# A change to a kernel

A Trainium2 kernel in Tile. Each change is traced through the code before it is run; then its result is given, and at the end why.

## The inputs

The reference program's inputs, by name, type and shape:

~~~text
x: float32 [2, 128, 64, 64]
L0_conv_gn_w: float32 [128]
L0_conv_gn_b: float32 [128]
L0_conv_w_qkv: float32 [384, 128]
L0_conv_b_qkv: float32 [384]
L0_conv_w_proj: float32 [128, 128]
L0_conv_b_proj: float32 [128]
L1_ffn_sigma: float32 [16]
L1_ffn_phi: float32 [4096, 16]
L1_ffn_M_u: float32 [4, 3, 128, 128]
L1_ffn_M_phi_plus: float32 [4, 16, 128, 128]
L1_ffn_M_phi_minus: float32 [4, 16, 128, 128]
L1_ffn_log_weights: float32 [4]
L1_ffn_gumbel: float32 [4]
~~~

## The kernel

This version passes the check below. Parts that the changes do not touch are left out, as marked.

~~~python
from contextlib import ExitStack
import numpy as np
import concourse.bacc as bacc
import concourse.bass as bass
import concourse.tile as tile
from concourse import mybir
from concourse._compat import with_exitstack
from concourse.bass_utils import run_bass_kernel_spmd
from concourse.masks import make_identity
F32 = mybir.dt.float32
F16 = mybir.dt.float16
F32R = mybir.dt.float32r
# ... lines 13 to 16 left out
P = 128
B, C, HH, WW = 2, 128, 64, 64
L = HH * WW
NH = 4
CH = C // NH
NT = L // P
NQ = L // 512
# ... lines 24 to 33 left out
BP = NI // 2
# ... lines 35 to 39 left out
WC = 4
NCH = NW // WC
NB = 2
BQ = NI // 4
NF16 = 160
NCH16 = 10
NS = NF16 // NCH16 // 2
HS = NS // 2
NDQ = 2 * BQ
PARTS = (107, 107, 106)
# ... lines 50 to 56 left out
NV = 3
# ... lines 58 to 65 left out
def conv_attn_hybrid(ctx: ExitStack, tc: tile.TileContext, io):
# ... lines 67 to 88 left out
    def pool(stack, name, bufs=1, **kw):
# ... lines 90 to 93 left out
    def chain(*parts):
        for p in parts:
            yield from p
# ... lines 97 to 164 left out
    def layer0(tok, px, last, side, beside_last):
        with ExitStack() as l0:
# ... lines 167 to 296 left out
            def divide(b, h, c, accs, wait):
# ... lines 298 to 301 left out
                parts = [accs[CH * n : CH * n + CH, :] for n in range(NV)]
# ... lines 303 to 332 left out
            beside = chain(steps, to_tokens(0, tok, xn, bank))
# ... lines 334 to 341 left out
            def close(b, h, i, acc):
                nonlocal done, accs
                c, half = divmod(i, 2)
# ... lines 345 to 356 left out
            for n, (b, pr) in enumerate(units):
                if n + 1 < len(units):
                    nxt = units[n + 1]
                    if nxt[1] == 0:
# ... lines 361 to 363 left out
                        beside = chain(beside, norm, after[3])
                    else:
                        after = prepare(*nxt, xn)
                        beside = chain(beside, after[3])
                else:
                    beside = beside_last(lambda n: p2.tile([P, NQ, 512], F32, tag=("qs", "ks")[n], name=f"stage{n}"), p2)
# ... lines 370 to 373 left out
                for g, i, m in order:
# ... lines 375 to 385 left out
                    for k, t in enumerate(tiles):
                        product(
                            ps[:, k, :],
                            ks[:, g, bass.ts(t, P)],
                            qs[:, g, bass.ts(i, 512)],
# ... lines 391 to 394 left out
                    own = slice(0, len(tiles))
# ... lines 396 to 400 left out
                    if m in (BESIDE if n + 1 < len(units) else BESIDE_LAST) and not early:
                        next(beside, None)
                    elif m in DONE:
                        next(done, None)
                if n + 1 < len(units):
                    for _ in beside:
                        pass
                    qs, ks, v, _ = after
                    beside = to_tokens(nxt[0], tok, xn, bank) if nxt[1] == 0 else iter(())
            while pending:
                late()
            for _ in beside:
                pass
            return done
    def layer0_any(tok, px, last, side, beside_last):
        with ExitStack() as l0:
# ... lines 417 to 424 left out
                return psum.tile([P, 2, 512], F32, tag="acc", name=name, bufs=1)[:, 0, :]
# ... lines 426 to 437 left out
            def normed(b):
                steps = group_norm(b, bank, p1, p2, px, False)
                xn = next(steps)
# ... lines 441 to 448 left out
            def keys_values(b, pr, xi):
# ... lines 450 to 452 left out
                def steps():
                    for i in range(NQ):
                        cols = bass.ts(i, 512)
                        t1, pa, tab = rotary_parts(b, pr, 1, i, xi)
                        nc.vector.scalar_tensor_tensor(
                            k[:, cols], pa, bqk[:, 1, pr, 0:1], tab[:, 0, :], ALU.add, ALU.mult
                        )
                        nc.gpsimd.tensor_tensor(k[:, cols], k[:, cols], t1, ALU.add)
# ... lines 461 to 463 left out
                    for i in range(NT // 8):
                        pv = bank(f"pv{u}_{i}").rearrange("p (t g c) -> p t g c", g=2, c=CH)
                        for t in range(8):
                            nc.tensor.matmul(
                                pv[:, t, :, :],
                                xi[:, bass.ts(8 * i + t, P)],
# ... lines 470 to 473 left out
                        nc.vector.tensor_tensor(
# ... lines 475 to 477 left out
                            ALU.add,
# ... lines 479 to 481 left out
            def rotary_parts(b, pr, s, i, xi):
                u = f"{b}_{pr}_{s}_{i}"
                cols = bass.ts(i, 512)
# ... lines 485 to 491 left out
                nc.vector.scalar_tensor_tensor(
                    t1, pb, bqk[:, s, pr, 1:2], tab[:, 1, :], ALU.add, ALU.mult
                )
                return t1, pa, tab
            def queries(b, pr, i, xi):
                cols = bass.ts(i, 512)
                t1, pa, tab = rotary_parts(b, pr, 0, i, xi)
                for g in range(2):
                    rows = slice(64 * g, 64 * g + CH)
                    dst = qz[g][rows, cols]
                    nc.vector.scalar_tensor_tensor(
                        dst, pa[rows, :], bqk[rows, 0, pr, 0:1], tab[rows, 0, :], ALU.add, ALU.mult
                    )
                    nc.gpsimd.tensor_tensor(dst, dst, t1[rows, :], ALU.add)
                    nc.gpsimd.memset(qz[g][64 * g + CH : 64 * g + CH + 1, cols], 0.0)
            def row_maxima(b, pr, k):
                u = f"{b}_{pr}"
                part = p2.tile([P, 2, NT, NQ], F32, tag="part", name=f"part{u}")
                for t in range(NT):
                    for i in range(NQ):
                        for g in range(2):
                            pm = bank(f"pm{u}_{t}_{i}_{g}")
                            nc.tensor.matmul(
                                pm, qz[g][:, bass.ts(t, P)], k[:, bass.ts(i, 512)], start=True, stop=True
                            )
                            nc.vector.reduce_max(part[:, g, t, i : i + 1], pm, axis=AX.X)
                neg = p2.tile([P, 2, NT], F32, tag="neg", name=f"neg{u}")
                nc.vector.tensor_reduce(neg, part, AX.X, ALU.max, negate=True)
# ... lines 520 to 529 left out
            def attend(b, pr, k, v, chunk_read, beside):
                u = f"{b}_{pr}"
                def finish(i, accs):
                    back = bank(f"rec{u}_{i}")
                    ao = p2.tile([2 * CH, 512], F32, tag="ao", name=f"ao{u}_{i}")
                    for g in range(2):
                        row = slice(64 * g + CH, 64 * g + CH + 1)
                        rows = slice(64 * g, 64 * g + CH)
# ... lines 538 to 540 left out
                    for t in range(4):
                        nc.tensor.matmul(po[:, t, :], ao[:, bass.ts(t, P)], wp[:, pr, :], start=True, stop=True)
                    dst = tok[b][:, 4 * i : 4 * i + 4, :]
                    nc.vector.tensor_tensor(dst, po, dst, ALU.add)
# ... lines 545 to 554 left out
                for i in range(NQ):
                    acc = acc_bank(f"acc{u}_{i}")
                    late = None
                    for t in range(NT):
                        ps = pair_bank(f"s{u}_{i}_{t}")
                        for g in range(2):
                            nc.tensor.matmul(
                                ps[:, g, :], k[:, bass.ts(t, P)], qz[g][:, bass.ts(i, 512)], start=True, stop=True
# ... lines 563 to 570 left out
                        if t % 16 == 8:
                            next(beside, None)
# ... lines 573 to 575 left out
                    for g in range(2):
                        rows = slice(64 * g, 64 * g + CH + 1)
                        nc.scalar.copy(accs[rows, :], acc[rows, :])
                        row = slice(64 * g + CH, 64 * g + CH + 1)
# ... lines 580 to 582 left out
            units = [(b, pr) for b in range(B) for pr in range(2)]
# ... lines 584 to 604 left out
    rows = [dram.tile([2, DROWS, NF, C], F32, name=f"rows{b}") for b in range(B)]
    tables16 = dram.tile([2 * NCH16, 2, 2, 2, 4, NDQ, NS, 2 * NK], F16, name="tables16")
    rows16 = [dram.tile([2, 4, BQ, 2 * NF16, 2, C], F16, name=f"rows16_{b}") for b in range(B)]
    base = [dram.tile([C, NI, P], F32, name=f"base{b}") for b in range(B)]
    class LayerStats:
# ... lines 610 to 621 left out
        def close(self, tiles, eps=1e-5):
            own = slice(tiles[0], tiles[-1] + 1)
# ... lines 624 to 630 left out
        def prepare(self, tiles, mask):
            if self.nm is None:
                self.rm, self.nm = (self.p.tile([P, NT], F32, tag=f"l{n}", name=f"l{n}{self.u}", bufs=1) for n in ("rm", "nm"))
            own = slice(tiles[0], tiles[-1] + 1)
# ... lines 635 to 650 left out
    def weighted_sum(dst, src, w, first=lambda i: i):
        first(nc.vector.tensor_scalar(dst, src[:, 0], w[:, 0:1], None, ALU.mult))
        for i in range(1, NBR):
            nc.vector.scalar_tensor_tensor(dst, src[:, i], w[:, i : i + 1], dst, ALU.mult, ALU.add)
# ... lines 655 to 657 left out
    def layers(st, layer0, in_halves):
        psum_a = st.enter_context(ExitStack())
        aside = nc.gpsimd if in_halves else nc.sync
        tokens = [pool(st, f"tok{b}", side="right") for b in range(B)]
        tok = [tokens[b].tile([P, NI, C], F32, tag="t", name=f"tok{b}") for b in range(B)]
# ... lines 663 to 678 left out
        def normalise(b, stats, stage, gate=None):
            for i in range(NQ):
                while gate is not None and gate[0] <= i:
                    yield
                cols = bass.ts(i, 512)
                y = stage(i, 0)
                for t in range(4):
                    stats.normed(y[:, bass.ts(t, P)], 4 * i + t)
# ... lines 687 to 698 left out
                for t in range(4):
                    nc.tensor.transpose(pt[:, bass.ts(t, P)], y[:, bass.ts(t, P)], ident)
# ... lines 701 to 711 left out
        def by_turns(*parts):
            parts = list(parts)
            while parts:
                for part in list(parts):
                    if next(part, parts) is parts:
                        parts.remove(part)
                    else:
                        yield
        def branches16(spare):
# ... lines 721 to 729 left out
            turned = new([P, 4, NF16], "turned")
# ... lines 731 to 740 left out
        def filters16(spare):
# ... lines 742 to 744 left out
            for q in range(4):
                for lines in (slice(0, P), slice(P, NF16)):
                    nw = lines.stop - lines.start
                    tb = both[:nw, n % 2].rearrange("w (s h i x) -> w s h i x", s=2, h=2, i=2)
                    tbr = tb.rearrange("w s h i (o c k) -> w s h i c o k", c=2, k=NK)
                    for c in range(2):
                        ph = side[0](f"ph{n}_{c}")[:nw]
                        left = P * NB - 64 * q
                        for h in range(1 + (left > P)):
                            lags = slice(0, min(P, left - P * h))
                            nc.tensor.matmul(
                                ph,
                                turned[lags, 2 * h + c, lines],
# ... lines 758 to 778 left out
                    first, groups = lines.start // NS, nw // NS
                    for w in range(NS):
# ... lines 781 to 792 left out
        def branch_weights(new):
# ... lines 794 to 797 left out
            tc.keep_in_program_order(nc.vector.tensor_tensor(z, lg[:, 0, :], lg[:, 1, :], ALU.add))
# ... lines 799 to 818 left out
            nc.vector.tensor_tensor(wbr, wbr, soft, ALU.add)
# ... lines 820 to 830 left out
        def combined(raw_of, pm_of, coef):
# ... lines 832 to 840 left out
            for k in range(NK):
# ... lines 842 to 845 left out
                nc.vector.tensor_tensor(own[:, 0, :], pm[:, 0, :], pm[:, 1, :], ALU.add)
# ... lines 847 to 862 left out
        def beside_last(stage, spare=None):
# ... lines 864 to 868 left out
            if in_halves:
                branches16(spare)
                yield from by_turns(chain(normed, filters16(spare)), matrices16(spare))
# ... lines 872 to 882 left out
        def transform(p):
            fw = p.tile([P, NB, 2 * NF16] if in_halves else [P, 4, NF], F32, name="fw", bufs=1)
# ... lines 885 to 909 left out
        def guard(bank):
            n = 2 * NK + B
            pt = bank("spread")
            nc.tensor.transpose(pt[:n, :P], spread, ident)
            col = const.tile([n, 1], F32, name="spread_col")
            nc.vector.reduce_max(col, pt[:n, :P], axis=AX.X)
            yield
            pt = bank("spread_row")
            nc.tensor.matmul(pt[0:1, :n], col, ident[:n, :n], start=True, stop=True)
            ends = const.tile([1, 3], F32, name="spread_ends")
            nc.vector.tensor_reduce(ends[:, 0:1], pt[0:1, :NK], AX.X, ALU.max)
            nc.vector.tensor_reduce(ends[:, 1:2], pt[0:1, :NK], AX.X, ALU.min)
            nc.vector.tensor_reduce(ends[:, 2:3], pt[0:1, NK : 2 * NK], AX.X, ALU.max)
            nc.vector.tensor_scalar(ranges[:, 1 : 1 + B], pt[0:1, 2 * NK : n], 1.0 / MAX_RSTD, None, ALU.mult)
            nc.vector.tensor_scalar(ranges[:, 3:4], ends[:, 0:1], 1.0 / T_MOST, None, ALU.mult)
            nc.vector.tensor_scalar(ranges[:, 4:5], ends[:, 1:2], -1.0, 1.0 + T_LEAST, ALU.mult, ALU.add)
            nc.vector.tensor_scalar(ranges[:, 5:6], ends[:, 2:3], 1.0 / M_MOST, None, ALU.mult)
            nc.vector.tensor_scalar(ranges[:, 6:7], ends[:, 2:3], -1.0, 1.0 + M_LEAST, ALU.mult, ALU.add)
            yield
# ... lines 929 to 963 left out
        def attend(b, p, beside, closed, ready=lambda i: None):
            part = F32R
            den = p.tile([P, NT, NQ], F32, tag="den", name=f"den{b}")
            oT = p.tile([P, NQ, 512], F32, tag="oT", name=f"oT{b}")
            def scores(j, i, e, h):
                ps = psum.tile([P, 2, 512], F32, tag="st", name=f"y{b}_{j}_{i}_{h}")
                for q in range(2):
                    t = 4 * j + 2 * h + q
                    for n, (a, c) in enumerate(((hiT, hiT), (hiT, loT), (loT, hiT))):
                        nc.tensor.matmul(
                            ps[:, q, :],
                            a[0][:, bass.ts(t, P)],
                            c[0][:, bass.ts(i, 512)],
# ... lines 977 to 988 left out
            def turn(j, i, e, u):
                pt = bank(f"eT{b}_{j}_{i}_{u}")
                for t in range(4):
                    nc.tensor.transpose(pt[:, bass.ts(t, P)], e[:, t, bass.ts(u, P)], ident)
                eT = [p.tile([P, 512], part, tag=f"eT{n}", name=f"eT{n}_{b}_{j}_{i}_{u}", bufs=5) for n in range(2)]
# ... lines 994 to 996 left out
            def weigh(acc, first, es, start, stop):
                for t, (e, rest) in enumerate(es):
                    own = bass.ts(first + t, P)
# ... lines 1000 to 1007 left out
            def close(j, acc):
                fin = p.tile([P, 512], F32, tag="fin", name=f"fin{b}_{j}")
                if j:
                    nc.vector.tensor_tensor(fin, acc[:, 0, :], oT[:, j, :], ALU.add)
# ... lines 1012 to 1017 left out
                for t in range(4):
                    nc.tensor.transpose(pt[:, bass.ts(t, P)], fin[:, bass.ts(t, P)], ident)
                for t in range(4):
                    dst = tok[b][:, 4 * j + t, :]
                    nc.vector.scalar_tensor_tensor(
                        dst, pt[:, bass.ts(t, P)], rden[:, t : t + 1], dst, ALU.mult, ALU.add
                    )
                closed(j)
            def sums(j, i, e, eT, acc):
                es = []
                for t in range(4):
                    es.append([p.tile([P, 512], part, tag=f"ep{n}", name=f"ep{n}_{b}_{j}_{i}_{t}", bufs=4) for n in range(2)])
                    (nc.scalar.copy if t % 2 else nc.vector.tensor_copy)(es[t][0], e[:, t, :])
# ... lines 1031 to 1033 left out
                else:
                    weigh(acc[:, 1, :], 4 * j, es, True, True)
                    if j:
                        nc.vector.tensor_tensor(oT[:, i, :], acc[:, 1, :], oT[:, i, :], ALU.add)
# ... lines 1038 to 1045 left out
            for j in range(NQ):
                acc = psum.tile([P, 2, 512], F32, tag="acc", name=f"oacc{b}_{j}", bufs=1)
                for i in range(j, NQ):
# ... lines 1049 to 1052 left out
                    for h in range(2):
# ... lines 1054 to 1056 left out
                        next(beside, None)
                    if late is not None:
                        for _ in sums(*late[:3], eT, late[3]):
                            next(beside, None)
                        next(beside, None)
# ... lines 1062 to 1064 left out
            for _ in beside:
                pass
        def ordered(instruction):
            return tc.keep_in_program_order(instruction)
        STREAM = {(0, 0): 0, (0, 1): 2, (1, 0): 1, (1, 1): 0}
        FIRST = (0, BP + 1, BP)
        STEPS = [(b, ch, half) for b in range(B) for ch in range(NCH16) for half in range(2)]
        if in_halves:
            tables_in, tokens_in = [], []
        def fetch_tokens(n):
            if n >= len(STEPS):
                return
            b, ch, half = STEPS[n]
            row = 2 * C
            for g in range(2):
                own = rows16[b]
                at = NS * (2 * ch + g) + HS * half
                for par in range(2):
                    ordered(
                        nc.gpsimd.dma_start(
                            tokens_in[n % 3][64 * g : 64 * g + 64, par],
                            bass.AP(
                                tensor=own.tensor,
                                offset=own.offset + (par * 4 * BQ * 2 * NF16 + at) * row,
                                ap=[[NF16 * row, 2], [2 * NF16 * row, 4 * BQ], [1, HS * row]],
# ... lines 1090 to 1093 left out
        def fetch_tables(n):
            if n >= B * NCH16:
                return
            row = NS * 2 * NK
            for half, tt in enumerate(tables_in[n % 2]):
                for s in range(2):
                    for g in range(2):
                        own = tables16[2 * (n % NCH16) + g, s, half]
                        ordered(
# ... lines 1103 to 1126 left out
        def attend16(b, p, beside, closed, drain=True):
            den = p.tile([P, NT, NQ], F32, tag="den", name=f"den{b}")
            oT = p.tile([P, NQ, 512], F32, tag="oT", name=f"oT{b}")
            def scores(j, i, pair, h):
                ps = psum.tile([P, 2, 512], F32, tag="st", name=f"y{b}_{j}_{i}_{h}")
                e = p.tile([P, 2, 512], F32, tag="e", name=f"ey{b}_{j}_{i}_{h}", bufs=2)
                for q in range(2):
                    t = 4 * j + 2 * h + q
                    for n, (a, c) in enumerate(((hiT, hiT), (hiT, loT), (loT, hiT))):
                        nc.tensor.matmul(
                            ps[:, q, :],
                            a[0][:, bass.ts(t, P)],
                            c[0][:, bass.ts(i, 512)],
# ... lines 1140 to 1147 left out
                own = slice(2 * h, 2 * h + 2)
                nc.scalar.copy(pair[:, 0, own], e)
# ... lines 1150 to 1157 left out
            def weigh(acc, first, pair, start, stop):
                for t in range(4):
                    own = bass.ts(first + t, P)
# ... lines 1161 to 1168 left out
            def direct(j, i, pair):
                acc = psum.tile([P, 512], F32, tag="acc1", name=f"od{b}_{j}_{i}", bufs=1)
                weigh(acc, 4 * j, lambda m, t: pair[:, m, t, :], True, True)
                if j:
                    nc.vector.tensor_tensor(oT[:, i, :], acc, oT[:, i, :], ALU.add)
                else:
                    nc.vector.tensor_copy(oT[:, i, :], acc)
            def across(j, i, eT, acc):
                weigh(acc, 4 * i, lambda m, u: eT[:, m, :, u, :], i == j + 1, i == NQ - 1)
                for u in range(4):
                    both = p.tile([P, 4, P], F16, tag="both", name=f"both{b}_{j}_{i}_{u}", bufs=1)
                    nc.vector.scalar_tensor_tensor(
# ... lines 1181 to 1185 left out
                        ALU.add,
                        accum_out=den[:, 4 * i + u, j : j + 1],
                    )
            def total(j, acc):
                fin = oT[:, j, :]
                nc.vector.tensor_tensor(fin, acc, fin, ALU.add)
            def close(j):
# ... lines 1193 to 1197 left out
                for t in range(4):
                    nc.tensor.transpose(pt[:, bass.ts(t, P)], fin[:, bass.ts(t, P)], ident)
                for t in range(4):
                    dst = tok[b][:, 4 * j + t, :]
                    nc.vector.scalar_tensor_tensor(
                        dst, pt[:, bass.ts(t, P)], rden[:, t : t + 1], dst, ALU.mult, ALU.add
# ... lines 1204 to 1208 left out
            for n in range(len(order) + LAG):
                if n < len(order):
                    j, i = order[n]
                    pair = p.tile([P, 2, 4, 512], F16, tag="pair", name=f"pair{b}_{j}_{i}", bufs=2)
                    for h in range(2):
                        scores(j, i, pair, h)
                        next(beside, None)
# ... lines 1216 to 1221 left out
                if 0 < n <= len(order):
                    direct(*order[n - 1], pairs.pop(n - 1))
                    next(beside, None)
                if n >= LAG:
# ... lines 1226 to 1235 left out
                    next(beside, None)
            close(whole)
            if drain:
                for _ in beside:
                    pass
        paired = [None]
        def feed(b, p, bank, fw, stats=None, gate=None):
# ... lines 1243 to 1252 left out
            def parts(dst, pf):
                nc.scalar.activation(dst[:, 0], pf, AF.Copy, scale=U_SCALE)
                nc.vector.scalar_tensor_tensor(dst[:, 1], pf, U_SCALE, dst[:, 0], ALU.mult, ALU.subtract)
            def taps(i, uT):
# ... lines 1257 to 1260 left out
                nc.scalar.copy(oc, pt)
# ... lines 1262 to 1267 left out
                nc.vector.tensor_tensor(oc, pa, oc, ALU.add)
# ... lines 1269 to 1276 left out
            for i in range(NQ):
# ... lines 1278 to 1280 left out
                part = i // (NQ // NB)
                if in_halves:
                    stats.prepare(range(4 * i, 4 * i + 4), own_mask[:, part : part + 1])
# ... lines 1284 to 1286 left out
                if in_halves:
                    unr = un.rearrange("j (p r) d -> j r p d", r=2)
                    at = 2 * (i % (NQ // NB))
                    for m, size in enumerate(PARTS):
                        lines = slice(PARTS[0] * m, PARTS[0] * m + size)
                        pfs = [x[:size].rearrange("p (t c) -> p t c", c=C) for x in pair(f"pf{b}_{i}_{m}")]
                        for q, pf in enumerate(pfs):
                            own = slice(64 * q, 64 * q + 64)
                            nc.tensor.matmul(pf, fw[own, part, lines], unr[own], start=True, stop=True)
                        uh = p.tile([PARTS[0], 2, 4, 2, C], F16, tag="uh", name=f"uh{b}_{i}_{m}")[:size]
                        for q, pf in enumerate(pfs):
                            parts(uh[:, q].rearrange("w t h d -> w h t d"), pf)
                            for r in range(2):
                                queue.dma_start(
                                    rows16[b][r, 2 * part + q, at : at + 2, lines].rearrange("t w h d -> w t (h d)"),
# ... lines 1302 to 1304 left out
                else:
                    for c in range(2):
# ... lines 1307 to 1311 left out
                        nc.scalar.copy(uh, pf)
# ... lines 1313 to 1320 left out
                if in_halves:
                    nc.scalar.copy(uT[:, 2:, :], pt)
# ... lines 1323 to 1332 left out
                if in_halves and i % (NQ // NB) == NQ // NB - 1:
                    own = mask[:, P * part : P * part + P]
                    if part == 0:
# ... lines 1336 to 1351 left out
            for c in range(2):
                pf = bank(f"pl{b}_{c}")[:, :C]
                nc.tensor.matmul(pf, fw[:, 2 + c, :], un[:, 3, :], start=True, stop=True)
                nc.scalar.copy(ul[:, c, :], pf)
# ... lines 1356 to 1366 left out
        with ExitStack() as l1:
# ... lines 1368 to 1370 left out
            with ExitStack() as part:
                p = pool(part, "l1_a")
                gate = [0]
                def second_parts(n):
                    if n < NQ and not in_halves:
                        low = p.tile([P, 2, 512], F32, tag="low", name=f"low{n}")
                        nc.sync.dma_start(low, lows[n].rearrange("n p c -> p n c"))
                        copy = nc.vector.tensor_copy(loT[0][:, bass.ts(n, 512)], low[:, 0])
                        if n == 0:
                            tc.keep_in_program_order(copy)
                        nc.vector.tensor_copy(lo[0][:, bass.ts(n, 512)], low[:, 1])
# ... lines 1382 to 1393 left out
                if in_halves:
                    steps = chain(left, rest16(p, stats.steps()), second)
                else:
                    steps = chain(left, stats.steps(), filters(p, fw), matrices(p), second)
                (attend16(0, p1, steps, closed) if in_halves else attend(0, p1, steps, closed, ready))
            right0.close()
            if in_halves:
                early = pool(middle, "early", side="right")
                tables_early = [early.tile([P, 2 * BQ + 1, NS, 2 * NK], F16, name=f"tables_e{n}") for n in range(2)]
# ... lines 1403 to 1412 left out
            with ExitStack() as part:
                p = pool(part, "l1_b", 2)
# ... lines 1415 to 1421 left out
                def closed(j):
                    fed.take(range(4 * j, 4 * j + 4))
                    fed.close(range(4 * j, 4 * j + 4))
                    own = slice(2 * j, 2 * j + 2)
# ... lines 1426 to 1431 left out
                if in_halves:
                    ahead = spaced(first_fetch())
                    feed_1 = feed(1, late_pool, lambda name: banked[0](name), fw, fed, fed_to)
                    beside = chain(feed(0, late_pool, bank, fw), by_turns(ahead, feed_1))
                    attend16(1, p1, beside, closed, drain=False)
# ... lines 1437 to 1441 left out
        pc = pool(st, "ff_psum", space=bass.MemoryType.PSUM)
# ... lines 1443 to 1445 left out
        if in_halves:
            tokens_in.append(pf.tile([P, 2, HS, 2, C], F16, name="tokens2"))
            tables_in.append(
                [px.tile([P, 2 * BQ + 1, NS, 2 * NK], F16, tag=f"b{n}", name=f"tables_b{n}") for n in range(2)]
# ... lines 1450 to 1454 left out
        def two_banks(name):
            pt = pc.tile([P, 2, 512], F32, tag="cv", name=name, bufs=3)
            return [pt[:, q, :] for q in range(2)]
        def one_bank(name):
            if in_halves:
                return two_banks(name)[0]
            return pc.tile([P, 512], F32, tag="bk", name=name)
        def chunk(turn, b, ro, ch, s):
            row = FIRST[STREAM[ro, s]]
            halves = []
            for n in range(2):
                tt, ut = tables_in[n][:, turn], tokens_in[:, n, turn]
                for g in range(4):
                    w0 = NW * g + WC * ch + WC // 2 * n
                    for ci in range(2):
                        part = slice(32 * g + BP * ci, 32 * g + BP * ci + BP)
                        nc.sync.dma_start(
                            tt[part, :, :],
# ... lines 1473 to 1478 left out
                        nc.gpsimd.dma_start(
                            ut[part, :, :], rows[b][ci, row : row + BP, w0 : w0 + WC // 2, :]
# ... lines 1481 to 1490 left out
        def filters_of(tt, own, par, at):
            x = tt[own, 0 : 2 * BQ, at, :]
            lines, (slot, _), (one, size) = x.ap
            return bass.AP(
                tensor=x.tensor,
                offset=x.offset,
                ap=[list(lines), [slot * (BQ + par), 2], [slot, BQ], [one, size]],
            )
        def convolve16(u, half, tables, ut, xs):
            th, tl = tables
            items = [(par, at) for par in range(2) for at in range(HS)]
            for burst in BURSTS:
                pus = []
                for par, at in (items[n] for n in burst):
                    pu = pc.tile([P, 2, 512], F32, tag="cv", name=f"cv{u}_{par}_{at}", bufs=3)
                    for n, (h, tt) in enumerate(((0, th), (1, th), (0, tl))):
                        for g in range(2):
                            own = slice(64 * g, 64 * g + 64)
                            ordered(
                                nc.tensor.matmul(
                                    pu[:, g, :],
                                    ut[own, par, at, h, :],
                                    filters_of(tt, own, par, HS * half + at),
                                    start=(n == 0),
                                    stop=(n == 2),
                                )
                            )
                    pus.append((par, at, pu))
                yield
                for par, at, pu in pus:
                    pur = pu.rearrange("d g (s o k) -> d s k g o", s=2, k=NK)
                    for s in range(2):
                        hi, lo = (
                            x[:, s].rearrange("d k (r w g o) -> d r w k g o", r=2, w=HS, g=2)[:, par ^ s, at] for x in xs
                        )
                        nc.scalar.copy(hi, pur[:, s])
                        nc.vector.tensor_tensor(lo, pur[:, s], hi, ALU.subtract)
                yield
        def mix16(ch, half, xh, xl, acc, ohs):
# ... lines 1530 to 1542 stand in the diff
                pus = []
                for g2 in range(2):
                    pu = pc.tile([P, 2, 512], F32, tag="cv", name=f"cv{u}_{w}_{g2}", bufs=3)
                    for h in range(2):
                        grp = slice(64 * g2 + 32 * h, 64 * g2 + 32 * h + 32)
                        ordered(
                            nc.tensor.matmul(
                                pu[:, h, :], ut[grp, w % 2, :], tt[grp, w % 2, :], start=True, stop=True
                            )
                        )
                    pus.append(pu)
                yield
                for g2, pu in enumerate(pus):
                    at = 128 * w + 64 * g2
                    hi = xh[:, :, at : at + 64].rearrange("d k (h c) -> d k h c", h=2)
                    nc.scalar.copy(hi, pu.rearrange("d h (c k) -> d k h c", k=NK))
                    nc.vector.tensor_tensor(
                        seconds[n % 2][:, :, w, 64 * g2 : 64 * g2 + 64].rearrange("d k (h c) -> d k h c", h=2),
                        pu.rearrange("d h (c k) -> d k h c", k=NK),
                        hi,
                        ALU.subtract,
                    )
        def mix(n, ch, s, xh, acc, oh):
            first = [KQ * w + i if n % 2 == 0 else w + WC * i for w in range(WC) for i in range(KQ)]
            lows = [(mxr[:, k, s, :], seconds[n % 2][:, k]) for k in first]
            firsts = [(m[:, k, s, :], xh[:, k, :]) for k in range(NK) for m in (mxl, mxr)]
            order, at = [], 0
            for w in range(WC):
                own = lows[: 2 * KQ] if w == 0 else lows[KQ * (w + 1) : KQ * (w + 2)]
                more = 3 * KQ - len(own)
                order.append(own + firsts[at : at + more])
                at += more
            for w, products in enumerate(order):
                for i, (m, x) in enumerate(products):
                    ordered(
                        nc.tensor.matmul(
                            acc,
# ... lines 1580 to 1582 left out
                            stop=(s == 1 and w == WC - 1 and i == len(products) - 1),
# ... lines 1584 to 1587 left out
            if s == 1:
                (nc.scalar.copy if ch % 2 else nc.vector.tensor_copy)(oh[:, bass.ts(ch, 512)], acc)
            yield
        def back16(b, ro, oh, outs, p, gw, chunks):
            ohr = oh.rearrange("e (q w) -> e q w", q=BQ)
# ... lines 1593 to 1595 left out
            def load_had(q2):
                if begin and q2 < BQ // 2:
                    hads.append(p.tile([P, 2, NB * P], F32, tag="had", name=f"had{b}_{ro}_{q2}"))
                    aside.dma_start(hads[q2], baser[:, ro, 2 * q2 : 2 * q2 + 2, :])
# ... lines 1600 to 1603 left out
            for q2 in range(BQ // 2):
                u = f"{b}_{ro}_{q2}_{chunks[0]}"
# ... lines 1606 to 1608 left out
                for q, pt in enumerate(pair):
                    for n, m in enumerate(chunks):
                        own = slice(2 * BACKS[m], 2 * BACKS[m] + 2 * NBACK)
                        ordered(nc.tensor.transpose(pt[:, n, :], ohr[:, BQ - 1 - 2 * q2 - q, own], ident))
                for q, pt in enumerate(pair):
                    own = slice(0, len(chunks))
                    (nc.scalar.copy if q else nc.vector.tensor_copy)(v[:, q, own, :], pt[:, own, :])
                yield
                pt = one_bank(f"bk{u}").rearrange("p (q j) -> p q j", q=2)
                for q in range(2):
                    for n, m in enumerate(chunks):
                        ordered(
# ... lines 1621 to 1624 left out
                dst = outr[:, ro, 2 * q2 : 2 * q2 + 2, :]
                nc.vector.tensor_tensor(dst, pt, hads[q2] if begin else dst, ALU.add)
                yield
            if ro == 1 and chunks[-1] == len(BACKS) - 1:
                write_out(b, outs)
        def write_out(b, outs):
            for i in range(4):
                cols = bass.ts(i, L // 4)
                (nc.scalar if i % 2 else nc.sync).dma_start(io["out"][b][:, cols], outs[b][:, cols])
        def back(b, ro, oh, outs, p):
            end = (b, ro) == (B - 1, 1)
            ohr = oh.rearrange("e (w p c) -> e c p w", c=2, p=BP)
# ... lines 1637 to 1640 left out
            if ro == 0:
                outs[b] = tokens[1].tile([P, L], F32, tag="t", name=f"out{b}")
            outr = outs[b].rearrange("p (j q r) -> p r q j", q=BP, r=2)
            if end:
                whole = pf.tile([P, BP // 4, 12, P], F32, tag="xh", name="whole", bufs=2)
                ends = [(whole[:, p4, :4], whole[:, p4, 4:]) for p4 in range(BP // 4)]
                for p4 in range(BP // 4):
                    nc.sync.dma_start(ends[p4][0], baser[:, ro, 4 * p4 : 4 * p4 + 4, :])
            def turned(p4):
                u = f"{b}_{ro}_{p4}"
                if end:
                    had, v = ends[p4][0], ends[p4][1].rearrange("p (c q) x -> p c q x", c=2)
                else:
                    had = p.tile([P, 4, P], F32, tag="had", name=f"had{u}", bufs=1)
                    nc.sync.dma_start(had, baser[:, ro, 4 * p4 : 4 * p4 + 4, :])
                    v = p.tile([P, 2, 4, C], F32, tag="v", name=f"v{u}", bufs=1)
                for c in range(2):
                    if end:
                        pt = pc.tile([P, 512], F32, tag="cv", name=f"vt{u}_{c}", bufs=3)
                    else:
                        pt = one_bank(f"vt{u}_{c}")
                    pt = pt.rearrange("p (q c) -> p q c", c=C)
                    for q in range(4):
                        ordered(nc.tensor.transpose(pt[:, q, :], ohr[:, c, BP - 1 - 4 * p4 - q, :], ident))
                    (nc.scalar.copy if c else nc.vector.tensor_copy)(v[:, c, :, :], pt)
                    yield had, v
            def inverse(p4, had, v):
                if end and p4 % 2:
                    pt = pc.tile([P, 512], F32, tag="acc", name=f"bk{b}_{ro}_{p4}")
                else:
                    pt = one_bank(f"bk{b}_{ro}_{p4}")
                pt = pt.rearrange("p (q j) -> p q j", j=P)
                for q in range(4):
                    for c in range(2):
                        ordered(
                            nc.tensor.matmul(pt[:, q, :], v[:, c, q, :], gw[:, c, :], start=(c == 0), stop=(c == 1))
                        )
                nc.vector.tensor_tensor(outr[:, ro, 4 * p4 : 4 * p4 + 4, :], pt, had, ALU.add)
            if end:
                parts = []
                for p4 in range(BP // 4 + 1):
                    if p4 < BP // 4:
                        parts.append(list(turned(p4))[-1])
                    if p4:
                        inverse(p4 - 1, *parts[p4 - 1])
            else:
                for p4 in range(BP // 4):
                    for parts in turned(p4):
                        yield
                    inverse(p4, *parts)
                    yield
            if ro == 1:
                write_out(b, outs)
        def inverse_of(p):
            turn = p.tile([2 * NBACK, len(BACKS), NB * P], F32, name="turn", bufs=1)
            aside.dma_start(turn, io["gw16"])
            own = mask[: 2 * NBACK].unsqueeze(1).to_broadcast([2 * NBACK, len(BACKS), NB * P])
            nc.vector.scalar_tensor_tensor(turn, turn, OUT_SCALE, own, ALU.mult, ALU.mult)
            return turn
        def spectral():
            nonlocal late_pool
            banked[0] = one_bank
            paired[0] = two_banks
            beside, late = feed_1, iter(())
            most = len(BACKS) - 1
            homes = {(0, 0): (tokens[0], "t"), (0, 1): (px, "a"), (1, 0): (None, "oh"), (1, 1): (tokens[0], "t")}
            ohs, last_back = {}, True
            for n, (b, ch, half) in enumerate(STEPS):
                u = f"{b}_{ch}_{half}"
                if n == len(STEPS) // B:
                    for _ in beside:
                        pass
                    right1.close()
# ... lines 1714 to 1720 stand in the diff
                        pass
                    parts = [back16(b, r, ohs[b, r], outs, late_pool, gw16, range(most)) for r in range(2)]
# ... lines 1723 to 1735 stand in the diff
                for r in range(2):
                    if (b, r) not in ohs:
                        pool_, tag = homes[b, r]
                        ohs[b, r] = (pool_ or late_pool).tile(
                            [P, BQ * 2 * NF16], F32, tag=tag, name=f"oh{b}_{r}", bufs=1
                        )
                late = mix16(ch, half, *xs, acc, [ohs[b, r] for r in range(2)])
            for _ in by_turns(late, beside):
                pass
            for r in range(2):
                for _ in back16(B - 1, r, ohs[B - 1, r], outs, late_pool, gw16, [most]):
                    pass
        outs = [None, None]
        if in_halves:
            spectral()
            return
        late = iter(())
        fw = transform(late_pool)
        beside = chain([None] * WC, feed(1, late_pool, one_bank, fw, fed))
        steps = 0
        for b in range(B):
            for ro in range(2):
                oh = (late_pool if ro else tokens[0]).tile(
                    [P, L], F32, tag="oh" if ro else "t", name=f"oh{b}_{ro}", bufs=1
                )
                for ch in range(NCH):
                    acc = pc.tile([P, 512], F32, tag="acc", name=f"m{b}_{ro}_{ch}")
                    for s in range(2):
                        u = f"{b}_{ro}_{ch}_{s}"
                        halves = chunk(steps % 2, b, ro, ch, s)
                        xh = pf.tile([P, NK, WC * 4 * 2 * BP], F32R, tag="xh", name=f"xh{u}", bufs=2)
                        parts = convolve(steps, u, halves, xh)
                        for _ in parts:
                            next(late, None)
                            next(beside, None)
                        late = mix(steps, ch, s, xh, acc, oh)
                        steps += 1
                for _ in beside:
                    pass
                if (b, ro) == (0, 0):
                    right1.close()
                    late_pool = pool(right1, "out", 2, side="right")
                beside = back(b, ro, oh, outs, late_pool)
        for _ in chain(late, beside):
# ... lines 1780 to 1787 left out
    nc.vector.tensor_scalar(bad, bad, -1.0, 1.0, ALU.mult, ALU.add)
# ... lines 1789 to 1793 left out
def _rotary():
# ... lines 1795 to 1806 left out
    for h in range(NH):
        pr, g = divmod(h, 2)
        own = slice(CH * h, CH * h + CH)
# ... lines 1810 to 1815 left out
    own = np.arange(L).reshape(NB, P, NI // NB).swapaxes(1, 2).ravel()
# ... lines 1817 to 1828 left out
def _transforms():
# ... lines 1830 to 1839 left out
    fw_160 = np.stack(turn(blocks[:, None], NF16), axis=1).astype(np.float32)
    fw_160 = fw_160.reshape(NB, P, 2, NF16).swapaxes(0, 1)
    groups = [x.reshape(-1, NS).T.ravel() for x in np.split(np.arange(NF16), [P])]
    fw16 = fw_160[..., np.concatenate(groups)].reshape(P, 4, NF16)
    gw_all = np.stack(turn(blocks[:, None], NF16), axis=1).transpose(2, 1, 0) / NF16
    gw_all = gw_all.reshape(NCH16, 2, 2, HS, 2, NB * P).transpose(0, 2, 3, 1, 4, 5).reshape(NF16, 2, NB * P)
    gw16 = np.stack([gw_all[at : at + NBACK].reshape(2 * NBACK, NB * P) for at in BACKS], axis=1).astype(np.float32)
    gw16[:2, 1:] = 0.0
    return {
        "fw": fw,
        "fw_160": fw_160.reshape(P, NB, 2 * NF16),
# ... lines 1851 to 1854 left out
def _layouts(a):
# ... lines 1856 to 1858 left out
    for s in range(2):
        for h in range(NH):
            pr, g = divmod(h, 2)
            rows = slice(64 * g, 64 * g + CH)
            for sw in range(2):
                ch = C * s + (CH * h + np.arange(CH) ^ sw)
                wqk[:, s, pr, sw, rows] = w[ch].T
                bqk[rows, s, pr, sw] = bias[ch]
# ... lines 1867 to 1874 left out
    out = {
        "x": a["x"].reshape(B, C, L),
# ... lines 1877 to 1906 left out
def kernel(**inputs):
# ... lines 1908 to 1913 left out
    io["out"] = nc.dram_tensor("out", (B, C, L), F32, kind="ExternalOutput").ap()
# ... lines 1915 to 1917 left out
    return r.results[0]["out"].reshape(B, C, HH, WW)
~~~

## The check

Each version is built for the chip and then run in the instruction-level simulator with its race detector on. The run must end, and the outputs must be finite and agree with the reference within bounds. A version can fail by a data race, a semaphore race, a deadlock, NaN or inf, wrong values, a read of memory that it has not written, or a refusal by the build. The simulator fills memory that was never written with NaN and refuses most reads of bytes that still belong to an earlier tile. Tile gives a tile its slot at its first write; tiles of one tag take their slots in the order in which the code first writes them, while other ready work may be reordered; a deadlock over slots is found when the kernel is built.

## Change 1, to the kernel above

~~~diff
--- before.py
+++ after.py
@@ -1530,13 +1530,20 @@
             products = [(m[:, k, s, :], xh[:, s, k, :]) for s in range(2) for k in range(NK) for m in (mxl, mxr)]
             products += [(mxr[:, k, s, :], xl[:, s, k, :]) for s in range(2) for k in range(NK)]
             for i, (m, x) in enumerate(products):
-                ordered(nc.tensor.matmul(acc, m, x, start=(i == 0), stop=(i == len(products) - 1)))
+                for g in range(2):
+                    lines = slice(64 * g, 64 * g + 64)
+                    ordered(
+                        nc.tensor.matmul(
+                            acc[:, g, :], m[lines], x[lines], start=(i == 0), stop=(i == len(products) - 1)
+                        )
+                    )
                 if (i + 1) % (2 * NK) == 0:
                     yield
             for ro, oh in enumerate(ohs):
-                part = acc[:, P * ro : P * ro + P].rearrange("e (w q c) -> e w q c", w=NS, c=2)
-                own = bass.ts(2 * ch + half, NS)
-                nc.scalar.copy(oh.rearrange("e (q w c) -> e w q c", w=NF16, c=2)[:, own], part)
+                part = acc[:, :, P * ro : P * ro + P].rearrange("e n (w q c) -> e n w q c", w=NS, c=2)
+                own = oh.rearrange("e (q w c) -> e w q c", w=NF16, c=2)[:, bass.ts(2 * ch + half, NS)]
+                nc.scalar.copy(own, part[:, 0])
+                nc.vector.tensor_tensor(own, part[:, 1], own, ALU.add)
         def convolve(n, u, halves, xh):
             for w in range(WC):
                 tt, ut = halves[w // 2]
@@ -1714,7 +1721,7 @@
                     late_pool = pool(right1, "out", 2, side="right")
                     gw16 = inverse_of(late_pool)
                     parts = [back16(0, r, ohs[0, r], outs, late_pool, gw16, range(most + 1)) for r in range(2)]
-                    beside = chain([None] * 6, *parts, guard(one_bank))
+                    beside = chain([None] * 3, *parts, guard(one_bank))
                 if b == B - 1 and NS * 2 * ch >= BACKS[most - 1] + NBACK and half == 0 and last_back:
                     last_back = False
                     for _ in beside:
@@ -1723,13 +1730,12 @@
                     beside = chain([None] * 3, *parts)
                 fetch(n)
                 xs = [pf.tile([P, 2, NK, 2 * P], F16, tag=f"x{n}", name=f"x{n}_{u}", bufs=2) for n in range(2)]
-                acc = pc.tile([P, 512], F32, tag="acc", name=f"m{u}", bufs=2)[:, : 2 * P]
+                acc = pc.tile([P, 2, 512], F32, tag="acc", name=f"m{u}", bufs=1)[:, :, : 2 * P]
                 conv = convolve16(u, half, tables_in[n // 2 % 2], tokens_in[n % 3], xs)
                 for _ in conv:
                     next(late, None)
                     next(conv)
-                    next(beside, None)
-                    if b and ch == 0:
+                    for _ in range(3 if (b, ch, half) == (B - 1, 0, 1) else 1):
                         next(beside, None)
                 for _ in late:
                     pass
~~~

### Trace

1. The diff, hunk by hunk.
 - `mix16`, products: each full matmul becomes two, over partitions `lines` = 0-63 and 64-127, into `acc[:, 0]` and `acc[:, 1]`.
 - `mix16`, evacuation: one ScalarE copy becomes a ScalarE copy of `part[:, 0]` into `own`, then a VectorE add of `part[:, 1]`.
 - `spectral`, `beside` for image 1: the leading `[None] * 6` becomes `[None] * 3`.
 - `acc`: tag "acc", from one bank with `bufs=2` to `[P, 2, 512]` with `bufs=1`, sliced `[:, :, : 2 * P]`.
 - Pace: `next(beside)` was two per turn for `b and ch == 0`; it is now three per turn only for `(B - 1, 0, 1)`, else one.

2. PSUM room and banks. `[P, 2, 512]` F32 is 4096 bytes, two banks of 2 KiB. Tag "acc" was 2 × 1 bank and is now 1 × 2. Tag "cv" is 3 × 2 = 6. The total on the `in_halves` path stays 8 of 8, since `one_bank` returns half of a "cv" tile there. `acc[:, 0, 0:256]` is the first half of one bank, `acc[:, 1, 0:256]` the first half of the next.

3. Row tiles. Does the pair of half matmuls write one bank from two row tiles? The Trainium skill's PSUM page warns that TensorE writes from different row tiles into one bank collide and that software must keep them apart. Here g=0 (rows 0-63) only writes bank 0 and g=1 (rows 64-127) only bank 1, for every i. When the slot turns over, the next step's g=0 again meets the bank that only g=0 wrote, and its readers stand between. The collision is excluded by `acc[:, g, :]`.

4. Accumulation flags. With `start=(i == 0)`, the first matmul of each g clears the written bits of its own bank only. The interleaving is (i0,g0) start bank 0, (i0,g1) start bank 1, (i1,g0) add to bank 0, and so on to the stop at `len(products) - 1`. No start clears another open group, because the zero region is one bank.

5. Value. `m` is `[128, 128]` per (k, s), `x` is `xh[:, s, k, :]` of shape `[128, 256]`; both are sliced on dim 0 alike, so the operands start at partition 0 or 64 together. The contraction over 128 rows is the sum of the two halves, and `part[:, 0] + part[:, 1]` restores it in fp32. Only rounding order differs.

6. Evacuation shapes. NS = 160 // 10 // 2 = 8. `part` per ro is 128 columns = w 8 × q 8 × c 2; BQ is 8 by that count. `part[:, 0]` is `[P, 8, 8, 2]`. `own` is `oh` viewed as `[P, 160, 8, 2]`, sliced by `ts(2 * ch + half, 8)`: trip 0 gives w 0-7, ch 4 half 1 gives 72-79, ch 9 half 1 gives 152-159. Shapes agree. Three free dims for a VectorE two-tensor op also stand in `convolve16`'s `lo` subtraction. The add takes one PSUM input (`part[:, 1]`) and one SBUF input (`own`), and the limit is one tensor from PSUM. Input and output alias exactly, fp32 element by element.

7. Who wrote `own` before the add reads it? The ScalarE copy in the line above writes exactly those bytes through the same tile; the dependency is tracked and gets a semaphore. The two engines read different banks of `acc`, so even an overlap of the ro=1 copy (bank 0) with the ro=0 add (bank 1) is no collision.

8. Does one "acc" slot lock up? Step n's `acc` is first written when `late` for n runs, during iteration n+1. Its copies and adds are traced at the latest by `for _ in late: pass` of n+1. Step n+1's first mix matmul is traced in iteration n+2. So every reader of slot n precedes the first write of n+1 in program order, and those readers depend only on earlier matmuls and on `oh`. It costs a stall, with no cycle.

9. The slot of `oh1_1`. `homes[1, 1]` and `homes[0, 0]` both name `tokens[0]`, "t", `bufs=1`. `oh1_1` gets its slot at its first write, in the evacuation of mix for n=20, traced in iteration 21. Are all reads of `oh0_0` by `back16(0, 0, ...)` traced before that under the new pace?
 `back16` shows two yields per q2 and BQ // 2 = 4 trips: 8 steps, the last transposes in step 7. mix16 yields three times per step (6·NK products, a yield each 2·NK), so the evacuation comes in the fourth `next(late)`, or in the drain loop.
 BURSTS is left out; eight items and three "cv" slots make at least three bursts likely.
 Three bursts: n=20 spends 3 Nones; n=21 spends 9 steps before the drain, at least 8.
 Four bursts: n=20 spends 3 Nones and one back step; n=21 spends 9 more before the fourth `next(late)`, making 10.
 More bursts only add steps. The reads come first either way.

10. The opposite edge: does `back16(0, 0)` start before the last mix of image 0 has written `oh0_0`? That mix (n=19) is `late` in iteration 20. The first three `next(beside)` calls meet the Nones. A fourth follows the fourth `next(late)`, which has run the evacuation; with three bursts the drain runs before any back step. `[None] * 3` matches three single steps, so the old data is never read ahead of its writing.

11. "cv" slots under triple steps. `next(beside)` comes after `next(conv)`, which traces the evacuations of the burst, so no convolution tile is left without readers there. Each printed back or guard step writes its bank and traces its reader before yielding. Three steps in a row take slots in turn and free them. The lines 1606 to 1608 that make `pair` are left out, but its copies stand before the yield.

12. Other users of the pace. During b=0 the old condition `b and ch == 0` was false, so one step per turn as before. From ch 1 on of image 1 it is also one. `for _ in beside: pass` before the last backs drains what remains, `guard` included. The final `[most]` backs run after `by_turns(late, beside)` has traced the last add. The inner `for _ in range(...)` only rebinds `_`, unused in the outer loop.

13. Weighing. No fault was met. The riskiest new access is the first write of `oh1_1` into `oh0_0`'s slot under the altered pace, closed by `range(3 if (b, ch, half) == (B - 1, 0, 1) else 1)`, which gives at least 9 steps where 8 are needed. Next is the split accumulation, closed by one bank per row half. What remains open is only the omitted BURSTS and `back16` lines. The forecast is that the version passes.

Verdict before the run: it passes the check (chance of passing: 90 in 100).

### Result

The version passed the check. It also gave the right result on a Trainium2 chip.

## Why change 1 passed

A near version deadlocked:

~~~text
DeadlockException: Deadlock detected!
Tile oh1_1_20958 (needed by I-21311, InstTensorCopy from kernel.py::1545) is waiting for a slot of tag 't' of pool 'tok0' (bufs=1); all of that tag's slots are held by oh0_0_14872.
Tile had0_1_1_21628 (needed by I-21629, InstDMACopy from kernel.py::1606) is waiting for a slot of tag 'had' of pool 'out' (bufs=2); all of that tag's slots are held by had0_0_3_21289, had0_1_0_21626.
Tile m1_0_1_20965 (needed by I-21349, InstMatmult from kernel.py::1536) is waiting for a slot of tag 'acc' of pool 'ff_psum' (bufs=1); all of that tag's slots are held by m1_0_0_20672.
[cut]
~~~

From that version to this one:

~~~diff
--- before.py
+++ after.py
@@ -1722,5 +1722,5 @@
                     gw16 = inverse_of(late_pool)
                     parts = [back16(0, r, ohs[0, r], outs, late_pool, gw16, range(most + 1)) for r in range(2)]
-                    beside = chain([None] * 6, *parts, guard(one_bank))
+                    beside = chain([None] * 3, *parts, guard(one_bank))
                 if b == B - 1 and NS * 2 * ch >= BACKS[most - 1] + NBACK and half == 0 and last_back:
                     last_back = False
@@ -1736,6 +1736,5 @@
                     next(late, None)
                     next(conv)
-                    next(beside, None)
-                    if b and ch == 0:
+                    for _ in range(3 if (b, ch, half) == (B - 1, 0, 1) else 1):
                         next(beside, None)
                 for _ in late:
~~~

The weak place is slot "t" of `tokens[0]` with `bufs=1`: `homes` gives it to `oh0_0` and then `oh1_1`. `oh1_1` is first written when the mix of step 20 is evacuated, traced in iteration 21. By then `back16(0, 0, ...)` must have traced its last read of `oh0_0`, the transposes of its 7th step.

The near version had `[None] * 6` and two calls a turn. With three bursts (`BURSTS` is not printed), step 20 spends its six calls on the Nones and step 21 makes only six back steps before the evacuation. The read of step 7 then comes after it. The message fits: `oh1_1` waits for `oh0_0`, and `m1_0_1` waits for `m1_0_0`, the only "acc" slot, whose copy waits for `oh1_1`. The late transposes are `ordered` behind those matmuls, so likely they are never reached.

Here `[None] * 3` and `range(3 if (b, ch, half) == (B - 1, 0, 1) else 1)` spend three Nones and then give nine steps. In the kernel before the change, which had the slower pace, "acc" with `bufs=2` let the next mix go on. The rule comes from the code and the message: with one slot for "t" and one for "acc", all `ordered` reads of the old tile must be traced before the next mix's matmuls, which wait for the new tile's first write.

The trace in hindsight. The cause is right; step 9 decided it by counting back steps before `oh1_1`'s first write, and step 10 closed the opposite edge. Step 13 is false in "at least 9 steps where 8 are needed": `oh0_0` is last read by the transposes of step 7, as step 9 says, so seven suffice. The other counts hold: BQ 8, four trips, three yields in `mix16`, 9 steps for three bursts and 10 for four. Step 9 rests on the left-out `BURSTS`, covered for every count from three up; the near run's deadlock fits three, since four would have given eight back steps. Step 11 rests partly on the left-out lines of `back16`. The pass settles both doubts for this version, and the chip run gave the right result.

To carry over. When an accumulator goes from two slots to one, recount the interleaved steps at the first write of any tile that reuses a one-slot tag: every read of the old tile that would otherwise be `ordered` behind matmuls waiting for that write must be traced before those matmuls, while readers started earlier still follow the old tile's last write.
